# A change to a kernel

A Trainium2 kernel in raw Bass. Each change is traced through the code before it is run; then its result is given, and at the end why.

## The inputs

From the reference program:

~~~python
kernel_name = 'mk_xattn_ffn_d4_seqx_r4_22c72f'
~~~

The reference program's inputs, by name, type and shape:

~~~text
x: float32 [8, 256, 256]
ctx_768: float32 [8, 256, 192]
mask_BxS2_bf1: bool [8, 256]
L0_xattn_Wq: float32 [256, 256]
L0_xattn_Wk: float32 [192, 256]
L0_xattn_Wv: float32 [192, 256]
L0_xattn_Wo: float32 [256, 256]
L0_ffn_Wr: float32 [256, 8]
L0_ffn_W1: float32 [8, 256, 1024]
L0_ffn_W2: float32 [8, 1024, 256]
L1_xattn_Wv: float32 [128, 256]
L1_xattn_bv: float32 [128]
L1_xattn_Wt: float32 [128, 192]
L1_xattn_bt: float32 [128]
L1_ffn_wqkv: float32 [2, 256, 1536]
L1_ffn_q_scale: float32 [2, 64]
L1_ffn_k_scale: float32 [2, 64]
L1_ffn_wo: float32 [2, 512, 256]
L1_ffn_ln_g: float32 [2, 256]
L1_ffn_ln_b: float32 [2, 256]
L1_ffn_w1: float32 [2, 256, 1364]
L1_ffn_b1: float32 [2, 1364]
L1_ffn_w2: float32 [2, 682, 256]
L1_ffn_b2: float32 [2, 256]
L2_xattn_Wq: float32 [256, 256]
L2_xattn_bq: float32 [256]
L2_xattn_Wk: float32 [192, 256]
L2_xattn_bk: float32 [256]
L2_xattn_Wv: float32 [192, 256]
L2_xattn_bv: float32 [256]
L2_xattn_Wo: float32 [256, 256]
L2_xattn_bo: float32 [256]
L2_xattn_scale: float32 [1]
L2_ffn_Wg: float32 [256, 8]
L2_ffn_W1: float32 [8, 256, 1024]
L2_ffn_b1: float32 [8, 1024]
L2_ffn_W2: float32 [8, 1024, 256]
L2_ffn_b2: float32 [8, 256]
L2_ffn_Ws1: float32 [256, 1024]
L2_ffn_bs1: float32 [1024]
L2_ffn_Ws2: float32 [1024, 256]
L2_ffn_bs2: float32 [256]
L3_xattn_Wq: float32 [256, 256]
L3_xattn_Wk: float32 [192, 256]
L3_xattn_Wv: float32 [192, 256]
L3_xattn_Wo: float32 [256, 256]
L3_xattn_bo: float32 [256]
L3_ffn_router_weight: float32 [16, 256]
L3_ffn_router_bias: float32 [16]
L3_ffn_w_gate: float32 [16, 128, 256]
L3_ffn_w_up: float32 [16, 128, 256]
L3_ffn_w_down: float32 [16, 256, 128]
~~~

## The kernel

This version passes the check below. Parts that the changes do not touch are left out, as marked.

~~~python
from contextlib import ExitStack
import numpy as np
import concourse.bass as bass
from concourse import mybir
F32 = mybir.dt.float32
BF16 = mybir.dt.bfloat16
F32R = mybir.dt.float32r
U8, U32, I32 = mybir.dt.uint8, mybir.dt.uint32, mybir.dt.int32
ALU = mybir.AluOpType
ACT = mybir.ActivationFunctionType
AX_X = mybir.AxisListType.X
ds = bass.ds
P = 128
B, S, D = 8, 256, 256
T = B * S
NT = T // P
KD = D // P
DC = 192
KC = [P, DC - P]
GROUP = 512
NG = T // GROUP
TPG = GROUP // P
EPS = 1e-5
HUGE = 1e30
HEADS, HD, SLOT = 16, 16, 32
E, FF = 8, 1024
FC = FF // P
# ... lines 28 to 31 left out
DEPTH, LH, LD, WIN = 2, 8, 64, 128
INNER = LH * LD
HID = int(D * 4 * 2 / 3)
HC_FF = -(-HID // P)
HPAD = HC_FF * P
# ... lines 37 to 50 left out
    def __init__(self, sem, base):
        self.sem, self.base = sem, base
    def __call__(self, n):
        return self.sem, self.base + n
    def spent(self, n):
        self.base += n
class Steps:
    def __init__(self, count, i=0, per=0):
        self.count, self.at, self.n = count, i * per, 0
# ... lines 60 to 69 left out
        self.nc, self.ctx, self.dram, self.counts, self.tensors = nc, ctx, dram, {}, 0
# ... lines 71 to 74 left out
        self.xT = self.sb("xn_T", [P, KD, T])
# ... lines 76 to 80 left out
        self.ones = self.sb("ones", [P, P])
        self.half = self.sb("pow_half", [P, 2, P])
        self.zero = self.sb("zero", [P, 1, D])
        self.ps = ctx.enter_context(nc.psum_tensor("ps", [P, 8, 512], F32))
    def sb(self, name, shape, dt=F32, ctx=None):
        self.tensors += 1
        return (ctx or self.ctx).enter_context(self.nc.sbuf_tensor(f"{name}_{self.tensors}", shape, dt))
    def sig(self, name):
        return self.counts[name]
# ... lines 90 to 93 left out
        def _(dve):
            for name in SIGNALS:
                if name != "set_up":
                    dve.sem_inc(c.sig(name).sem, START)
        @block.sync
        def _(sp):
            for name, dst in (("x", c.x), ("ctxT", c.ctxT), ("ident", c.eye)):
                sp.dma_start(dst[:], c.dram[name]).then_inc(loaded.sem, 16)
            sp.wait_ge(*set_up(4))
            rows = c.dram["rows_in"][0:SLOT_ROWS].rearrange("(a p) d -> p a d", p=P)
            sp.dma_start(rows, c.zero[:].to_broadcast([P, SLOT_ROWS // P, D])).then_inc(c.sig("scratch_zeroed").sem, 16)
            sp.wait_ge(*loaded(48))
        @block.gpsimd
        def _(pool):
            nc.gpsimd.memset(c.ones[:], 1.0).then_inc(set_up.sem, 1)
            nc.gpsimd.memset(c.half[:, 0], 0.5).then_inc(set_up.sem, 1)
            nc.gpsimd.memset(c.half[:, 1], -0.5).then_inc(set_up.sem, 1)
            nc.gpsimd.memset(c.zero[:], 0.0).then_inc(set_up.sem, 1)
            pool.sem_inc(set_up.sem, START)
            pool.wait_ge(*set_up(4))
# ... lines 114 to 119 left out
        def _(sp):
            sp.dma_start(c.dram["out"], c.x[:]).then_inc(stored.sem, 16)
            sp.wait_ge(*stored(16))
# ... lines 123 to 129 left out
    def __init__(self, c, sb, shape):
        self.nc = c.nc
        self.sum, self.diff, self.square, self.scaled, self.mean, self.total = (
            sb("mo_" + n, shape) for n in ("sum", "diff", "square", "scaled", "mean", "total"))
# ... lines 134 to 143 left out
    nc, ctx = c.nc, ExitStack()
    stepped, variance, powered = c.sig("dve_step"), c.sig("variance"), c.sig("powered")
    normed, turned, put = c.sig("normed"), c.sig("turned"), c.sig("xT_put")
    RING = 4
    count = [0]
    with ctx:
        def sb(name, shape):
            return c.sb("ln_" + name, shape, ctx=ctx)
        rstd, var = sb("rstd", [P, NT]), sb("var", [P, NT])
        moments = Moments(c, sb, [P, NT])
        block = ctx.enter_context(nc.Block(no_gpsimd_drain=True))
# ... lines 155 to 170 left out
        def _(pool):
            for n, (lo, hi) in enumerate(NORM_GROUPS):
                pool.wait_ge(*variance(n + 1))
                nc.gpsimd.tensor_tensor(rstd[:, lo:hi], var[:, lo:hi], c.half[:, 1, lo:hi], ALU.pow
                                        ).then_inc(powered.sem, 1)
            pool.wait_ge(*powered(len(NORM_GROUPS)))
        if fetch:
            @block.sync
            def _(sp):
                fetch(sp)
        if transposed:
            @block.tensor
            def _(pe):
                for t in range(NT):
                    if t >= RING:
                        pe.wait_ge(*put(t - RING + 1))
                    pe.wait_ge(*normed(t + 1))
                    for k in range(KD):
                        ins = nc.tensor.transpose(c.ps[:, t % RING, k * P:(k + 1) * P], c.xn[:, t, k * P:(k + 1) * P],
                                                  c.ident[:])
                    ins.then_inc(turned.sem, 1)
            @block.scalar
            def _(act):
                for t in range(NT):
                    act.wait_ge(*turned(t + 1))
                    nc.scalar.copy(c.xT[:, :, t * P:(t + 1) * P],
                                   c.ps[:, t % RING, 0:D].rearrange("p (k t) -> p k t", k=KD)).then_inc(put.sem, 1)
    stepped.spent(count[0])
    for sgn, n in ((variance, len(NORM_GROUPS)), (powered, len(NORM_GROUPS)), (normed, NT)):
# ... lines 200 to 203 left out
def shifted_norm_phase(c, z, zstats, w_in, affine, fetch):
    nc, ctx = c.nc, ExitStack()
# ... lines 206 to 209 left out
    normed, turned, put = c.sig("normed"), c.sig("turned"), c.sig("xT_put")
    RING, H = 4, D // 2
# ... lines 212 to 214 left out
        def sb(name, shape):
            return c.sb("sn_" + name, shape, ctx=ctx)
        half, var = sb("half", [P, 2, NT, 2]), sb("var", [P, NT])
        mr, up, first = sb("mr", [P, 2, NT]), sb("up", [P, 2, NT]), sb("first", [1, B])
        zn = sb("zn", [P, NT, D])
        by_half, by_row = Moments(c, lambda n, s: sb("h" + n, s), [P, NT, 2]), Moments(c, sb, [P, NT])
        block = ctx.enter_context(nc.Block(no_gpsimd_drain=True))
# ... lines 222 to 251 left out
        def _(pool):
            for n, (lo, hi) in enumerate(NORM_GROUPS):
                pool.wait_ge(*variance(n + 1))
                nc.gpsimd.tensor_tensor(mr[:, 1, lo:hi], var[:, lo:hi], c.half[:, 1, lo:hi], ALU.pow
                                        ).then_inc(powered.sem, 1)
            pool.wait_ge(*powered(len(NORM_GROUPS)))
        @block.sync
        def _(sp):
            fetch(sp)
# ... lines 261 to 302 left out
    for sgn, n in ((halves, 1), (shifted, 1), (variance, len(NORM_GROUPS)), (powered, len(NORM_GROUPS)),
                   (raised, len(NORM_GROUPS)), (raised_put, len(NORM_GROUPS)), (normed, NT), (turned, NT), (put, NT),
                   (first_set, 1), (first_made, 1)):
        sgn.spent(n)
def xattn_phase(c, tag, masked=False, scale=0.25, biased=False, scale_in=False):
    nc, ctx, dram = c.nc, ExitStack(), c.dram
# ... lines 309 to 312 left out
    (loaded, mstep, k_proj, k_put, k_rest, q_proj, q_put, q_rest, stepped, variance, powered, normed, turned, x_put, v_proj, v_put, scored, max_put, max_turned, topped, scored_T, exped, weighed, o_put, o_turned, inverted, o_normed, on_turned, on_put, y_done, y_added, bias_added) = (
        c.sig(n) for n in names)
# ... lines 315 to 319 left out
    PAIRS, HALF, CH, HPCH, SLOTS = HEADS // 2, HEADS // 2, 4, 4, 8
# ... lines 321 to 325 left out
    MAX_AT = ROWS_M
    ROWS_S = ROWS_M + 1
    K_LOADS = 6 + 2 * masked
    with ctx:
        def sb(name, shape, dt=F32):
            return c.sb("xa_" + name, shape, dt, ctx)
# ... lines 332 to 352 left out
        block = ctx.enter_context(nc.Block(no_gpsimd_drain=True))
# ... lines 354 to 438 left out
        def _(pe):
# ... lines 440 to 466 left out
            def project_values(b):
# ... lines 468 to 471 left out
                for kt in range(2):
                    at = b * S + kt * P
# ... lines 474 to 611 left out
        def _(act):
# ... lines 613 to 646 left out
            def top_queries(b, half):
                act.wait_ge(*max_sent[half](16 * b + 16))
                for j in range(2):
                    at = 64 * j + MAX_AT
# ... lines 651 to 668 left out
            for j in range(2):
                at = 64 * j + MAX_AT
# ... lines 671 to 724 left out
        def _(dve):
            bank = c.ps[:, W_BANK].rearrange("p (c t) -> p c t", c=KD)
            chain = Steps(stepped)
            def find_moments(n):
# ... lines 729 to 733 left out
                st, at = c.stats[:, lo:hi], (slice(None), slice(lo, hi))
# ... lines 735 to 782 left out
            def maximum(b, h):
                half, col = h // HALF, 4 * (h % 2) + h % HALF // 2
# ... lines 785 to 800 left out
            def add(b):
                dve.wait_ge(*y_done(b + 1))
# ... lines 803 to 851 left out
    for sgn in (variance, powered):
# ... lines 853 to 856 left out
    for sgn in (k_sent, q_sent):
# ... lines 858 to 860 left out
    for par in range(2):
# ... lines 862 to 864 left out
    for sgn, n in ((k_proj, 1), (k_put, 1), (k_rest, 1), (q_proj, 1), (q_put, 1), (q_rest, 1),
                   (normed, 1), (turned, 1), (x_put, 1), (v_proj, 1), (v_put, 1), (scored, HEADS),
                   (max_put, HEADS), (max_turned, 2), (topped, 2), (scored_T, HEADS), (exped, HEADS), (weighed, CH),
                   (o_put, CH), (o_turned, 2), (inverted, 2), (o_normed, 2), (on_turned, 1), (on_put, 1), (y_done, 1),
                   (y_added, 1)):
# ... lines 870 to 889 left out
        ins = nc.tensor.transpose(c.ps[:, lg_bank, t * n:(t + 1) * n], lgT[0:n, t * P:(t + 1) * P],
                                  c.ident[0:n, 0:n])
    ins.then_inc(made.sem, 1)
def softmax_router(c, tag, top, weights, slots, rows_back, firsts, passed=None, shared=None):
    nc, ctx = c.nc, ExitStack()
    loaded, made, copied, step_s = c.sig("weights_in"), c.sig("logits"), c.sig("logitsT_put"), c.sig("dve_step")
    shifted, exped, chosen, counted = c.sig("shifted"), c.sig("exped"), c.sig("chosen"), c.sig("counted")
    with ctx:
        def sb(name, shape):
            return c.sb("ro_" + name, shape, F32, ctx)
        wr, lgT, tri = sb("wr", [P, KD, E]), sb("lgT", [P, T]), sb("tri", [P, E, E])
        upto, edges, own_row = sb("upto", [P, P]), sb("edges", [P, NT - 1]), sb("own_row", [P, NT])
        v, pr, hot = sb("v", [P, NT, E]), sb("pr", [P, NT, E]), sb("hot", [P, 2, NT, E])
        gt, eq, rank = sb("gt", [P, NT, E, E]), sb("eq", [P, NT, E, E]), sb("rank", [P, NT, E])
        m, s = sb("m", [P, NT]), sb("s", [P, NT])
        before, run = sb("before", [P, 2, NT, E]), sb("run", [P, NT, E])
        kept, spare, place = sb("kept", [P, NT]), sb("spare", [P, NT]), sb("place", [P, 2, NT])
        total, over = sb("total", [P, E]), sb("over", [P, E, NT - 1])
        n_tiles, first, less = sb("n_tiles", [P, E]), sb("first", [P, E]), sb("less", [P, E, E])
        count = [0]
        def fetch(sp):
            sp.dma_start(wr[:], c.dram[tag + "wr"]).then_inc(loaded.sem, 16)
            sp.dma_start(upto[:], c.dram["upto"]).then_inc(loaded.sem, 16)
            sp.dma_start(own_row[:], c.dram["own_row"]).then_inc(loaded.sem, 16)
            for dst, name in ((tri, "tri8"), (edges, "tile_edges")):
                sp.dma_start(dst[:], c.dram[name].partition_broadcast(P)).then_inc(loaded.sem, 16)
            if shared:
                shared.fetch(sp)
        norm_phase(c, fetch=fetch)
        block = ctx.enter_context(nc.Block(no_gpsimd_drain=True))
        @block.tensor
# ... lines 921 to 937 stand in the diff
            act.wait_ge(*shifted(1))
            nc.scalar.activation(pr[:].rearrange("p t e -> p (t e)"), v[:].rearrange("p t e -> p (t e)"),
# ... lines 940 to 945 stand in the diff
            per_token = [P, NT, E]
            dve.wait_ge(*made(NG + 1))
            dve.wait_ge(*loaded(80))
            lg = c.ps[:, 6, 0:NT * E].rearrange("p (t e) -> p t e", e=E)
# ... lines 950 to 960 left out
            ins.then_inc(chosen.sem, 1)
            dve.wait_ge(*counted(1))
# ... lines 963 to 1011 left out
            if shared:
                shared.add(dve, 0)
            count[0] = step.n
    step_s.spent(count[0])
    loaded.spent(80)
    made.spent(NG + 1)
# ... lines 1018 to 1026 stand in the diff
    assert parts % 2 == 0
# ... lines 1028 to 1034 stand in the diff
            pool.wait_ge(*zeroed(16))
            for t in range(NT):
# ... lines 1037 to 1047 stand in the diff
            with sp.Fori(0, parts // 2) as i:
                for s in range(2):
# ... lines 1050 to 1063 stand in the diff
                    pe.wait_ge(*put(2 * i + s - 1))
                    for a in range(PART):
                        for k in range(KD):
                            ins = nc.tensor.transpose(c.ps[:, 6 * s + a // 2, (a % 2 * KD + k) * P:(a % 2 * KD + k + 1) * P],
                                                      xg[:, s, a, k * P:(k + 1) * P], c.ident[:])
                    ins.then_inc(turned.sem, 1)
        @block.scalar
# ... lines 1071 to 1076 stand in the diff
                    act.wait_ge(*turned(2 * i + s + 1))
                    nc.scalar.copy(xgT[:, ds((2 * i + s) * PART, PART)].rearrange("p a k t -> p (a k t)"),
                                   c.ps[:, 6 * s:6 * s + 2].rearrange("p b n -> p (b n)")).then_inc(put.sem, 1)
        @block.vector
# ... lines 1081 to 1086 stand in the diff
                    xt = c.x[:, ds(t, 1)].squeeze(1)
                    nc.vector.scalar_tensor_tensor(xt, c.xn[:, ds(t, 1)].squeeze(1), passed[:, ds(t, 1)], xt, ALU.mult,
                                                   ALU.add).then_inc(passing.sem, 1)
    sent.spent(16 * top * NT)
    turned.spent(parts)
    put.spent(parts)
    for par in range(2):
        in_par[par].spent(16 * (parts // 2))
    if shared:
        shared.spent()
# ... lines 1097 to 1138 stand in the diff
            dve.wait_ge(*self.y_done(TPG * g + tt + 1))
# ... lines 1140 to 1151 stand in the diff
    nc, ctx, first = c.nc, ExitStack(), tag == "L0f_"
    top = 1 if first else 2
    tiles = tile_count(top)
    loads = 2 if first else 4
    QUART = NT // 4
    w_in, h_done, h_put = [c.sig("even_expert_in"), c.sig("odd_expert_in")], c.sig("h_done"), c.sig("h_put")
    y_done, y_put, summed = c.sig("y_done"), c.sig("y_put"), c.sig("y_added")
    out_stored, back = c.sig("tile_stored"), [c.sig(f"quarter{q}_back") for q in range(4)]
    with ctx:
        weights = c.sb("weights", [P, top, NT], ctx=ctx)
        slots, rows_back = (c.sb(n, [P, top, NT], U32, ctx) for n in ("slots", "rows_back"))
        firsts = c.sb("firsts", [1, E + 1], I32, ctx)
# ... lines 1164 to 1184 stand in the diff
            return xgT[:, ds(n, 1)].squeeze(1)
        def experts(eng, body, after=None, pairs=(0, E // 2)):
            with eng.Fori(*pairs) as i:
                for par in range(2):
# ... lines 1189 to 1195 left out
        def for_spare_tiles(eng, signals):
            used = eng.value_load(firsts[0:1, E:E + 1], min_val=0, max_val=tiles)
            with eng.Fori(used, tiles):
                for sgn, n in signals:
                    eng.wait_ge(*sgn(used * n))
                    eng.sem_inc(sgn.sem, n)
        @block.sync
        def _(sp):
            def store(n, par, pair, spare=False):
                if not spare:
                    sp.wait_ge(*y_put(n + 1))
# ... lines 1207 to 1211 left out
            experts(sp, store, None, (E // 2 - 1, E // 2))
            with sp.Fori(sp.value_load(firsts[0:1, E:E + 1], min_val=0, max_val=tiles), tiles) as n:
                store(n, 0, 0, spare=True)
        @block.tensor
        def _(pe):
# ... lines 1217 to 1251 stand in the diff
                if first:
                    nc.vector.tensor_copy(y, c.ps[:, 4, 0:D]).then_inc(y_put.sem, 1)
# ... lines 1254 to 1260 stand in the diff
                xt = c.x[:, t]
                for n in range(top):
                    got = xgT[:, t].rearrange("p k t -> p (k t)") if n else c.xn[:, t]
                    if n:
                        dve.wait_ge(*summed(top * t + n))
                    nc.vector.scalar_tensor_tensor(xt, got, weights[:, n, t:t + 1], xt, ALU.mult, ALU.add
                                                   ).then_inc(summed.sem, 1)
                dve.wait_ge(*summed(top * t + top))
# ... lines 1269 to 1274 stand in the diff
                    got = xgT[:, t].rearrange("p k t -> p (k t)") if n else c.xn[:, t]
                    nc.gpsimd.indirect_dma_start(got, None, c.dram["rows_out"][0:tiles * P],
                                                 bass.IndirectOffsetOnAxis(rows_back[:, n, t:t + 1], 0)
                                                 ).then_inc(back[t // QUART].sem, 16)
            for q in range(4):
                pool.wait_ge(*back[q](16 * top * QUART))
    for par in range(2):
# ... lines 1282 to 1289 stand in the diff
    summed.spent(top * NT)
def grouped_router(c, cw, x_lead, x_less, first):
    nc, ctx = c.nc, ExitStack()
    loaded, made, copied, step_s = c.sig("weights_in"), c.sig("logits"), c.sig("logitsT_put"), c.sig("dve_step")
    scored, lead_put, rest_put = c.sig("exped"), c.sig("x_lead_put"), c.sig("x_rest_put")
    n, per = E3, E3 // NGRP3
    with ctx:
        def sb(name, shape):
            return c.sb("gr_" + name, shape, F32, ctx)
        wr, lgT = sb("wr", [P, KD, n]), sb("lgT", [P, T])
        tri4, tri16, bias = sb("tri4", [P, per, per]), sb("tri16", [P, n, n]), sb("bias", [P, 1, n])
        score, choice, hot = sb("score", [P, NT, n]), sb("choice", [P, NT, n]), sb("hot", [P, NT, n])
        gt, eq, rank = sb("gt", [P, NT, n, n]), sb("eq", [P, NT, n, n]), sb("rank", [P, NT, n])
        gs, grank, s = sb("gs", [P, NT, NGRP3]), sb("grank", [P, NT, NGRP3]), sb("s", [P, NT])
        block = ctx.enter_context(nc.Block(no_gpsimd_drain=True))
        count = [0]
        @block.sync
        def _(sp):
            sp.dma_start(wr[:], c.dram["L3f_wr"]).then_inc(loaded.sem, 16)
            sp.dma_start(tri4[:], c.dram["tri4"].partition_broadcast(P)).then_inc(loaded.sem, 16)
            sp.dma_start(tri16[:], c.dram["tri16"].partition_broadcast(P)).then_inc(loaded.sem, 16)
            sp.dma_start(bias[:], c.dram["L3f_bias"].partition_broadcast(P)).then_inc(loaded.sem, 16)
            first["sync"](sp)
        @block.tensor
        def _(pe):
            pe.wait_ge(*loaded(64))
            logits_on_pe(c, pe, wr, lgT, n, made, copied)
            pe.wait_ge(*rest_put(NG))
            first["tensor"](pe)
        @block.scalar
        def _(act):
            for g in range(NG):
                act.wait_ge(*made(g + 1))
                nc.scalar.copy(lgT[0:n, g * GROUP:(g + 1) * GROUP], c.ps[0:n, g % 2, :]).then_inc(copied.sem, 1)
# ... lines 1324 to 1326 left out
            for g in range(NG):
                nc.scalar.copy(x_lead[:, :, g * GROUP:(g + 1) * GROUP], c.xT[:, :, g * GROUP:(g + 1) * GROUP]
                               ).then_inc(lead_put.sem, 1)
            first["scalar"](act)
        @block.gpsimd
        def _(pool):
            for g in range(NG):
                cols = slice(g * GROUP, (g + 1) * GROUP)
                pool.wait_ge(*lead_put(g + 1))
                nc.gpsimd.tensor_tensor(x_less[:, :, cols], c.xT[:, :, cols],
                                        x_lead[:, :, cols].bitcast(F32), ALU.subtract).then_inc(rest_put.sem, 1)
            pool.wait_ge(*rest_put(NG))
            first["gpsimd"](pool)
# ... lines 1340 to 1386 left out
def grouped_experts(c):
    nc, ctx = c.nc, ExitStack()
    w_in = [c.sig("even_expert_in"), c.sig("odd_expert_in")]
    w_lead, w_rest, h_done, gated = c.sig("w_lead_put"), c.sig("w_rest_put"), c.sig("h_done"), c.sig("gated")
    h_put, h_lead, h_rest = c.sig("h_put"), c.sig("h_lead_put"), c.sig("h_rest_put")
    y_done, y_added = c.sig("y_done"), c.sig("y_added")
    UP = KD * I3
    WE = 2 * UP + D
    with ctx:
        cw = c.sb("cw", [P, NT, E3], ctx=ctx)
        xh, xl = (c.sb("ge_" + n, [P, KD, T], F32R, ctx) for n in ("xh", "xl"))
        w = c.sb("ge_w", [P, 2, WE], ctx=ctx)
        wh, wl = (c.sb("ge_" + n, [P, 2, WE], F32R, ctx) for n in ("wh", "wl"))
        def load_two(sp):
            for e in range(2):
                sp.dma_start(w[:, e], c.dram["L3f_w"][e]).then_inc(w_in[e].sem, 16)
        def rise(pe, e, par, g):
            n = e * NG + g
            pe.wait_ge(*h_put(n - 1))
            pe.wait_ge(*w_rest(e + 1))
            cols = slice(g * GROUP, (g + 1) * GROUP)
            for m in range(2):
                for a, (wp, xp) in enumerate(((wh, xh), (wh, xl), (wl, xh))):
                    for k in range(KD):
                        at = m * UP + k * I3
                        ins = nc.tensor.matmul(c.ps[:, 2 * (g % 2) + m, :], wp[:, par, at:at + I3], xp[:, k, cols],
                                               start=(a == 0 and k == 0), stop=(a == 2 and k == KD - 1))
            ins.then_inc(h_done.sem, 1)
        def lead(act, e, par, pair):
# ... lines 1416 to 1419 left out
        def rest(pool, e, par):
            pool.wait_ge(*w_lead(e + 1))
            nc.gpsimd.tensor_tensor(wl[:, par], w[:, par], wh[:, par].bitcast(F32), ALU.subtract
                                    ).then_inc(w_rest.sem, 1)
            if isinstance(e, int) and e == 0:
                pool.wait_ge(*w_rest(1))
# ... lines 1426 to 1429 left out
        hh, hl = (c.sb("ge_" + n, [P, 2, GROUP], F32R, ctx) for n in ("hh", "hl"))
        block = ctx.enter_context(nc.Block(no_gpsimd_drain=True))
# ... lines 1432 to 1443 left out
        def _(sp):
            with sp.Fori(0, E3 // 2 - 1) as i:
                for par in range(2):
                    e = 2 * i + par
                    sp.wait_ge(*w_rest(e + 1))
                    sp.dma_start(w[:, par], c.dram["L3f_w"][ds(e + 2, 1)].squeeze(0)).then_inc(w_in[par].sem, 16)
# ... lines 1450 to 1482 left out
        def _(pool):
            def expert(e, par, more):
                for g in range(NG):
                    pool.wait_ge(*h_lead(e * NG + g + 1))
                    nc.gpsimd.tensor_tensor(hl[:, g % 2], h[:, g % 2], hh[:, g % 2].bitcast(F32), ALU.subtract
                                            ).then_inc(h_rest.sem, 1)
                    if g == 1 and more:
                        rest(pool, e + 1, 1 - par)
            experts(pool, expert)
            pool.wait_ge(*h_rest(NG * E3))
# ... lines 1493 to 1512 left out
    for sgn in w_in:
        sgn.spent(16 * E3 // 2)
    for sgn in (w_lead, w_rest):
        sgn.spent(E3)
    for sgn in (h_done, gated, h_put, h_lead, h_rest):
# ... lines 1518 to 1520 left out
def similarity_phase(c):
    nc, ctx = c.nc, ExitStack()
# ... lines 1523 to 1525 left out
    with ctx:
        def sb(name, shape):
            return c.sb("si_" + name, shape, F32, ctx)
# ... lines 1529 to 1532 left out
        block = ctx.enter_context(nc.Block(no_gpsimd_drain=True))
        H = B // 2
        @block.sync
        def _(sp):
            sp.dma_start(w[:], c.dram["L1x_w"]).then_inc(loaded.sem, 16)
            sp.dma_start(b[:], c.dram["L1x_b"]).then_inc(loaded.sem, 16)
# ... lines 1539 to 1569 left out
        def _(act):
            act.wait_ge(*loaded(32))
            with act.Fori(0, H) as i:
                for s in range(2):
                    act.wait_ge(*projected(2 * i + s + 1))
                    for side in range(2):
                        part = c.ps[:, s, side * S:(side + 1) * S]
                        nc.scalar.activation(vt[:, s, side], part, ACT.Identity, bias=b[:, side:side + 1])
                        ins = nc.scalar.activation(sq[:, s, side * S:(side + 1) * S], part, ACT.Square,
                                                   bias=b[:, side:side + 1])
# ... lines 1580 to 1600 left out
    for sgn in (projected, squared, summed, rooted, dotted, added):
        sgn.spent(B)
def local_projections(c, d, z, qT, kT, v, t1, t2, wqkv, w_in, fetch):
    nc, ctx, dram = c.nc, ExitStack(), c.dram
# ... lines 1605 to 1609 left out
    HALF = LD // 2
    with ctx:
        def sb(name, shape):
            return c.sb("lp_" + name, shape, F32, ctx)
# ... lines 1614 to 1618 left out
        block = ctx.enter_context(nc.Block(no_gpsimd_drain=True))
        SETUP = 6
        @block.sync
        def _(sp):
            sp.dma_start(gain[:], dram["L1f_gain"][d].partition_broadcast(P)).then_inc(loaded.sem, 16)
            sp.dma_start(rope[:], dram["rope"]).then_inc(loaded.sem, 16)
            fetch(sp)
# ... lines 1626 to 1776 left out
    for sgn, n in ((z_staged, 1), (h_turned, 1), (h_put, 1), (qkv_done, 2), (squared, 2), (v_put, 2), (summed, 2),
                   (rooted, 2), (lengthed, 2), (q_rot, 2), (k_rot, 2), (qk_turned, 4), (qk_put, 4)):
        sgn.spent(B * n)
def local_weighing(c, d, z, zstats, qT, kT, v, wo, mask, w, w_in):
    nc, ctx, dram = c.nc, ExitStack(), c.dram
# ... lines 1782 to 1784 left out
     weighed, o_put, y_done, added) = (c.sig(n) for n in names)
# ... lines 1786 to 1788 left out
        def sb(name, shape, dt=F32):
            return c.sb("lw_" + name, shape, dt, ctx)
# ... lines 1791 to 1796 left out
        block = ctx.enter_context(nc.Block(no_gpsimd_drain=True))
# ... lines 1798 to 1804 left out
        def _(sp):
            sp.dma_start(w[:], dram["L1f_w1"][d]).then_inc(w_in.sem, 16)
# ... lines 1807 to 1967 left out
    for sgn, n in ((q_staged, HC), (v_staged, 1), (scored, LH), (topped, LH), (negated, LH), (exped, LH),
                   (inverted, LH), (p_normed, LH), (p_turned, LH), (p_put, LH), (weighed, LH // 2), (o_put, 2),
                   (y_done, 1), (added, 2)):
# ... lines 1971 to 1984 left out
    nc, ctx, dram = c.nc, ExitStack(), c.dram
    loaded, affine_in, joined = c.sig("weights_in"), c.sig("affine_in"), c.sig("x_joined")
    h_done, gated, h_put = c.sig("h_done"), c.sig("gated"), c.sig("h_put")
    y_done, added = c.sig("y_done"), c.sig("y_added")
    with ctx:
        def sb(name, shape):
            return c.sb("lf_" + name, shape, F32, ctx)
        w2 = sb("w2", [P, HC_FF, D])
        b1, b2, affine = sb("b1", [P, 2, HC_FF]), sb("b2", [1, D]), sb("affine", [P, 2, KD])
# ... lines 1994 to 2001 left out
        (xh, xl), (w1h, w1l), (w2h, w2l), (hh, hl) = (
            [c.sb(f"lf_{n}_{part}", shape, F32R, ctx) for part in ("lead", "less")] for n, shape in (
                ("x", [P, KD, T]), ("w1", [P, KD, 2 * HPAD]), ("w2", [P, NH, D]), ("h", [P, NH + 1, GROUP])))
        x_lead, x_rest, w_lead, w_rest, h_lead, h_rest = (c.sig(n) for n in (
            "x_lead_put", "x_rest_put", "w_lead_put", "w_rest_put", "h_lead_put", "h_rest_put"))
        block = ctx.enter_context(nc.Block(no_gpsimd_drain=True))
# ... lines 2008 to 2052 left out
            def lead_x(g):
                cols = slice(g * GROUP, (g + 1) * GROUP)
                nc.scalar.copy(xh[:, :, cols], c.xT[:, :, cols]).then_inc(x_lead.sem, 1)
# ... lines 2056 to 2126 left out
            def _(sp):
                sp.wait_ge(*w_rest(NH))
                sp.dma_start(w1[:], dram["L1f_wqkv"][d + 1]).then_inc(c.sig("local_weights_in").sem, 16)
    w1_in.spent(16)
    loaded.spent(48)
    for sgn in (x_lead, x_rest):
        sgn.spent(NG)
    for sgn in (w_lead, w_rest):
        sgn.spent(NH + 1)
    for sgn in (h_done, gated, h_put, h_lead, h_rest):
# ... lines 2137 to 2145 left out
        w_in, zstats = c.sig("local_weights_in"), c.sb("lo_stats", [P, NT, 2, 2, 3], ctx=ctx)
# ... lines 2147 to 2159 left out
    for tag, w1, w2 in (("L0f_", a["L0_ffn_W1"], a["L0_ffn_W2"]),
                        ("L2f_", a["L2_ffn_W1"], a["L2_ffn_W2"])):
# ... lines 2162 to 2245 left out
def kernel(**inputs):
# ... lines 2247 to 2251 left out
    for name, a in _layouts(inputs).items():
        arrays[f"in_{name}_dram"] = a
        dram[name] = nc.dram_tensor(f"in_{name}_dram", a.shape, _mybir.dt.from_np(a.dtype), kind="ExternalInput").ap()
    out = nc.dram_tensor("out_0_dram", (B, S, D), _mybir.dt.float32, kind="ExternalOutput").ap()
    dram["out"] = out.rearrange("b (t p) d -> p (b t) d", p=P)
    for name, rows in (("rows_in", SLOT_ROWS + T), ("rows_out", SLOT_ROWS)):
        dram[name] = nc.dram_tensor(name, (rows, D), _mybir.dt.float32, kind="Internal").ap()
    for name in ("x_keys", "x_queries"):
        dram[name] = nc.dram_tensor(name, (B, 2 * D, S), _mybir.dt.float32, kind="Internal").ap()
# ... lines 2261 to 2264 left out
~~~

## The check

Each version is built for the chip and then run in the instruction-level simulator with its race detector on. The run must end, and the outputs must be finite and agree with the reference within bounds. A version can fail by a data race, a semaphore race, a deadlock, NaN or inf, wrong values, a read of memory that it has not written, or a refusal by the build. The simulator fills memory that was never written with NaN and refuses most reads of bytes that still belong to an earlier tile.

## Change 1, to the kernel above

~~~diff
--- before.py
+++ after.py
@@ -921,17 +921,20 @@
         def _(pe):
             pe.wait_ge(*loaded(80))
             logits_on_pe(c, pe, wr, lgT, E, made, copied, lg_bank=6)
+            def count_choices():
+                pe.wait_ge(*chosen(1))
+                flat = hot[:, top - 1].rearrange("p t e -> p (t e)")
+                nc.tensor.matmul(c.ps[:, 7, 0:NT * E], upto[:], flat, start=True, stop=True)
+                nc.tensor.matmul(c.ps[:, 7, NT * E:2 * NT * E], c.ones[:], flat, start=True, stop=True
+                                 ).then_inc(counted.sem, 1)
             if shared:
-                shared.rise(pe, 0)
-            pe.wait_ge(*chosen(1))
-            flat = hot[:, top - 1].rearrange("p t e -> p (t e)")
-            nc.tensor.matmul(c.ps[:, 7, 0:NT * E], upto[:], flat, start=True, stop=True)
-            nc.tensor.matmul(c.ps[:, 7, NT * E:2 * NT * E], c.ones[:], flat, start=True, stop=True
-                             ).then_inc(counted.sem, 1)
-            if shared:
-                shared.fall(pe, 0)
+                shared.products(pe, 0, count_choices)
+            else:
+                count_choices()
         @block.scalar
         def _(act):
+            if shared:
+                shared.lead_x(act, 0)
             for g in range(NG):
                 act.wait_ge(*made(g + 1))
                 nc.scalar.copy(lgT[0:E, g * GROUP:(g + 1) * GROUP], c.ps[0:E, g % 2, :]).then_inc(copied.sem, 1)
@@ -940,6 +943,13 @@
                                  ACT.Exp).then_inc(exped.sem, 1)
             if shared:
                 shared.activate(act, 0)
+        if shared:
+            @block.gpsimd
+            def _(pool):
+                shared.rest_x(pool, nc.gpsimd, 0)
+                shared.split_weights(pool)
+                shared.rest(pool, nc.gpsimd, 0)
+                pool.wait_ge(*shared.h_rest(FC))
         @block.vector
         def _(dve):
             step = Steps(step_s)
@@ -1018,9 +1028,11 @@
     copied.spent(NG)
     for sgn in (shifted, exped, chosen, counted):
         sgn.spent(1)
+    if shared:
+        shared.weights_spent()
 def tile_count(top):
     return top * T // P + E - 1
-def dispatch_phase(c, tag, top, slots, passed, xgT, load, shared=None):
+def dispatch_phase(c, tag, top, slots, passed, xgT, xg, load, load_w2, split_first, shared=None):
     nc, ctx = c.nc, ExitStack()
     PART = 4
     parts = -(-tile_count(top) // PART)
@@ -1028,7 +1040,6 @@
     sent, zeroed, in_par = c.sig("rows_sent"), c.sig("scratch_zeroed"), [c.sig("even_part_in"), c.sig("odd_part_in")]
     turned, put, passing = c.sig("turned"), c.sig("xT_put"), c.sig("dve_step")
     with ctx:
-        xg = c.sb("di_rows", [P, 2, PART, D], ctx=ctx)
         block = ctx.enter_context(nc.Block(no_gpsimd_drain=True))
         @block.gpsimd
         def _(pool):
@@ -1037,11 +1048,17 @@
                 for n in range(top):
                     nc.gpsimd.indirect_dma_start(c.dram["rows_in"], bass.IndirectOffsetOnAxis(slots[:, n, t:t + 1], 0),
                                                  c.xn[:, t], None).then_inc(sent.sem, 16)
+            if shared:
+                shared.finish(pool)
+            split_first(pool)
             pool.wait_ge(*sent(16 * top * NT))
         @block.sync
         def _(sp):
-            load(sp, 1, 1)
-            if not shared:
+            if shared:
+                load(sp, 0, 0)
+                load(sp, 1, 1, with_w2=False)
+            else:
+                load(sp, 1, 1)
                 load(sp, 0, 0)
             sp.wait_ge(*sent(16 * top * NT))
             rows = c.dram["rows_in"][0:parts * PART * P].rearrange("(a p) d -> p a d", p=P)
@@ -1050,14 +1067,13 @@
                     sp.wait_ge(*turned(2 * i + s - 1))
                     sp.dma_start(xg[:, s], rows[:, ds((2 * i + s) * PART, PART)]).then_inc(in_par[s].sem, 16)
             if shared:
-                shared.finish(sp)
-                load(sp, 0, 0)
+                sp.wait_ge(*turned(parts))
+                load_w2(sp, 1, 1)
         @block.tensor
         def _(pe):
             if shared:
                 with pe.Fori(1, NG) as g:
-                    shared.rise(pe, g)
-                    shared.fall(pe, g)
+                    shared.products(pe, g)
             with pe.Fori(0, parts // 2) as i:
                 for s in range(2):
                     pe.wait_ge(*in_par[s](16 * i + 16))
@@ -1071,6 +1087,7 @@
         def _(act):
             if shared:
                 with act.Fori(1, NG) as g:
+                    shared.lead_x(act, g)
                     shared.activate(act, g)
             with act.Fori(0, parts // 2) as i:
                 for s in range(2):
@@ -1081,6 +1098,8 @@
         def _(dve):
             if shared:
                 with dve.Fori(1, NG) as g:
+                    shared.rest_x(dve, nc.vector, g)
+                    shared.rest(dve, nc.vector, g)
                     shared.add(dve, g)
             else:
                 with dve.Fori(0, NT) as t:
@@ -1097,42 +1116,86 @@
     else:
         passing.spent(NT)
 class SharedExpert:
-    def __init__(self, c, ctx, w1, w2, b1):
-        self.c, self.w1, self.w2, self.b1 = c, w1, w2, b1
+    RING, LAG = 4, 2
+    def __init__(self, c, ctx, w1, w2, leads, rests):
+        self.c, self.w1, self.w2, (self.lead1, self.lead2), (self.rest1, self.rest2) = c, w1, w2, leads, rests
+        self.b1 = c.sb("sh_b1", [P, FC], ctx=ctx)
         self.b2 = c.sb("sh_b2", [1, D], ctx=ctx)
-        self.h = c.sb("sh_h", [P, FC, GROUP], ctx=ctx)
-        self.w_in = c.sig("shared_in")
+        self.h = c.sb("sh_h", [P, 2, GROUP], ctx=ctx)
+        self.hh, self.hl = (c.sb("sh_" + n, [P, self.RING, GROUP], F32R, ctx) for n in ("hh", "hl"))
+        self.xh, self.xl = (c.sb("sh_" + n, [P, KD, GROUP], F32R, ctx) for n in ("xh", "xl"))
+        self.w_in, self.w_rest = c.sig("shared_in"), c.sig("w_rest_put")
+        self.x_lead, self.x_rest = c.sig("x_lead_put"), c.sig("x_rest_put")
         self.h_done, self.h_put, self.y_done, self.y_added = (c.sig(n) for n in ("h_done", "h_put", "y_done",
                                                                                 "y_added"))
+        self.h_lead, self.h_rest = c.sig("h_lead_put"), c.sig("h_rest_put")
     def fetch(self, sp):
-        for dst, name in ((self.w1, "w1s"), (self.w2, "w2s"), (self.b1, "b1s"), (self.b2[:], "b2s")):
+        for dst, name in ((self.w1, "w1s"), (self.w2, "w2s"), (self.b1[:], "b1s"),
+                          (self.b2[:], "b2s")):
             sp.dma_start(dst, self.c.dram["L2f_" + name]).then_inc(self.w_in.sem, 16)
-    def rise(self, pe, g):
+    def split_weights(self, pool):
+        nc, lead_put = self.c.nc, self.c.sig("w_lead_put")
+        pool.wait_ge(*self.w_in(64))
+        for n, (w, lead, rest) in enumerate(((self.w1, self.lead1, self.rest1), (self.w2, self.lead2, self.rest2))):
+            nc.gpsimd.tensor_copy(lead, w).then_inc(lead_put.sem, 1)
+            pool.wait_ge(*lead_put(n + 1))
+            nc.gpsimd.tensor_tensor(rest, w, lead.bitcast(F32), ALU.subtract).then_inc(self.w_rest.sem, 1)
+    def lead_x(self, act, g):
+        act.wait_ge(*self.h_done(FC * g))
+        self.c.nc.scalar.copy(self.xh[:], self.c.xT[:, :, ds(g * GROUP, GROUP)]).then_inc(self.x_lead.sem, 1)
+    def rest_x(self, eng, nc_eng, g):
+        eng.wait_ge(*self.x_lead(g + 1))
+        nc_eng.tensor_tensor(self.xl[:], self.c.xT[:, :, ds(g * GROUP, GROUP)], self.xh[:].bitcast(F32), ALU.subtract
+                             ).then_inc(self.x_rest.sem, 1)
+    def rise(self, pe, g, f):
         nc, c = self.c.nc, self.c
-        pe.wait_ge(*self.w_in(64))
-        for f in range(FC):
-            pe.wait_ge(*self.h_put(FC * g + max(f - 1, 0)))
+        pe.wait_ge(*self.h_put(FC * g + max(f - 1, 0)))
+        for n, (w, x) in enumerate(((self.lead1, self.xh), (self.lead1, self.xl), (self.rest1, self.xh))):
             for k in range(KD):
-                ins = nc.tensor.matmul(c.ps[:, f % 2, :], self.w1[:, k, f * P:(f + 1) * P],
-                                       c.xT[:, k, ds(g * GROUP, GROUP)], start=(k == 0), stop=(k == KD - 1))
-            ins.then_inc(self.h_done.sem, 1)
-    def fall(self, pe, g):
+                ins = nc.tensor.matmul(c.ps[:, f % 2, :], w[:, k, f * P:(f + 1) * P], x[:, k],
+                                       start=(n == 0 and k == 0), stop=(n == 2 and k == KD - 1))
+        ins.then_inc(self.h_done.sem, 1)
+    def fall(self, pe, g, f):
         nc, c = self.c.nc, self.c
-        pe.wait_ge(*self.h_put(FC * g + FC))
+        pe.wait_ge(*self.h_lead(FC * g + f + 1))
+        pe.wait_ge(*self.h_rest(FC * g + f + 1))
+        for tt in range(TPG):
+            for n, (h, w) in enumerate(((self.hh, self.lead2), (self.hh, self.rest2), (self.hl, self.lead2))):
+                ins = nc.tensor.matmul(c.ps[:, 2 + tt, 0:D], h[:, f % self.RING, tt * P:(tt + 1) * P], w[:, f],
+                                       start=False, stop=(f == FC - 1 and n == 2))
+            if f == FC - 1:
+                ins.then_inc(self.y_done.sem, 1)
+    def products(self, pe, g, between=None):
+        nc, c = self.c.nc, self.c
+        if between:
+            pe.wait_ge(*self.w_rest(2))
+        pe.wait_ge(*self.x_rest(g + 1))
         pe.wait_ge(*self.y_added(TPG * g))
         for tt in range(TPG):
-            out = c.ps[:, 2 + tt, 0:D]
-            nc.tensor.matmul(out, c.ones[0:1, :], self.b2[:], start=True, stop=False)
-            for f in range(FC):
-                ins = nc.tensor.matmul(out, self.h[:, f, tt * P:(tt + 1) * P], self.w2[:, f], start=False,
-                                       stop=(f == FC - 1))
-            ins.then_inc(self.y_done.sem, 1)
+            nc.tensor.matmul(c.ps[:, 2 + tt, 0:D], c.ones[0:1, :], self.b2[:], start=True, stop=False)
+        for f in range(FC + self.LAG):
+            if f < FC:
+                self.rise(pe, g, f)
+            if f == FC // 2 and between:
+                between()
+            if f >= self.LAG:
+                self.fall(pe, g, f - self.LAG)
     def activate(self, act, g):
-        act.wait_ge(*self.w_in(64))
+        nc = self.c.nc
+        if isinstance(g, int):
+            act.wait_ge(*self.w_in(64))
         for f in range(FC):
             act.wait_ge(*self.h_done(FC * g + f + 1))
-            self.c.nc.scalar.activation(self.h[:, f], self.c.ps[:, f % 2, :], ACT.Silu, bias=self.b1[:, f:f + 1]
-                                        ).then_inc(self.h_put.sem, 1)
+            act.wait_ge(*self.h_rest(FC * g + f - 1))
+            nc.scalar.activation(self.h[:, f % 2], self.c.ps[:, f % 2, :], ACT.Silu, bias=self.b1[:, f:f + 1]
+                                 ).then_inc(self.h_put.sem, 1)
+            act.wait_ge(*self.h_put(FC * g + f + 1))
+            nc.scalar.copy(self.hh[:, f % self.RING], self.h[:, f % 2]).then_inc(self.h_lead.sem, 1)
+    def rest(self, eng, nc_eng, g):
+        for f in range(FC):
+            eng.wait_ge(*self.h_lead(FC * g + f + 1))
+            nc_eng.tensor_tensor(self.hl[:, f % self.RING], self.h[:, f % 2],
+                                 self.hh[:, f % self.RING].bitcast(F32), ALU.subtract).then_inc(self.h_rest.sem, 1)
     def add(self, dve, g):
         c = self.c
         for tt in range(TPG):
@@ -1140,12 +1203,17 @@
             xt = c.x[:, ds(g * TPG + tt, 1)].squeeze(1)
             c.nc.vector.scalar_tensor_tensor(xt, c.ps[:, 2 + tt, 0:D], 0.1, xt, ALU.mult, ALU.add
                                              ).then_inc(self.y_added.sem, 1)
-    def finish(self, sp):
-        sp.wait_ge(*self.y_done(TPG * NG))
+    def finish(self, eng):
+        eng.wait_ge(*self.y_done(TPG * NG))
+    def weights_spent(self):
+        self.w_in.spent(64)
+        self.c.sig("w_lead_put").spent(2)
+        self.w_rest.spent(2)
     def spent(self):
-        self.w_in.spent(64)
-        self.h_done.spent(FC * NG)
-        self.h_put.spent(FC * NG)
+        for sgn in (self.x_lead, self.x_rest):
+            sgn.spent(NG)
+        for sgn in (self.h_done, self.h_put, self.h_lead, self.h_rest):
+            sgn.spent(FC * NG)
         self.y_done.spent(TPG * NG)
         self.y_added.spent(TPG * NG)
 def expert_phases(c, tag):
@@ -1164,21 +1232,46 @@
         passed = c.sb("passed", [P, NT], ctx=ctx) if first else None
         w1 = c.sb("ex_w1", [P, 2, KD, FF], ctx=ctx)
         w2 = c.sb("ex_w2", [P, 2, FC, D], ctx=ctx)
+        w2_lead, w2_rest = (c.sb("ex_w2_" + n, [P, 2, FC, D], F32R, ctx) for n in ("lead", "rest"))
         b1 = c.sb("ex_b1", [P, 2, FC], ctx=ctx)
         b2 = c.sb("ex_b2", [P, 2, D], ctx=ctx)
-        shared = None if first else SharedExpert(c, ctx, w1[:, 0], w2[:, 0], b1[:, 0])
+        shared = None if first else SharedExpert(
+            c, ctx, w1[:, 0], w2[:, 0],
+            *((m[:, 1].rearrange("p f d -> p (f d)").rearrange("p (k f) -> p k f", k=KD), m[:, 0])
+              for m in (w2_lead, w2_rest)))
         softmax_router(c, tag, top, weights, slots, rows_back, firsts, passed, shared)
         xgT = c.sb("ex_tiles", [P, tiles + 1, KD, P], ctx=ctx)
-        def load(sp, e, par):
-            parts = [(w1[:, par], "w1"), (w2[:, par], "w2")]
-            parts += [] if first else [(b1[:, par], "b1")]
+        def load_w2(sp, e, par):
+            sp.dma_start(w2[:, par], c.dram[tag + "w2"][ds(e, 1)].squeeze(0)).then_inc(w_in[par].sem, 16)
+        def load(sp, e, par, with_w2=True):
+            parts = [(w1[:, par], "w1")] + ([] if first else [(b1[:, par], "b1")])
             for dst, name in parts:
                 sp.dma_start(dst, c.dram[tag + name][ds(e, 1)].squeeze(0)).then_inc(w_in[par].sem, 16)
+            if with_w2:
+                load_w2(sp, e, par)
             if not first:
                 sp.dma_start(b2[:, par], c.dram[tag + "b2"][ds(e, 1)].squeeze(0).partition_broadcast(P)
                              ).then_inc(w_in[par].sem, 16)
-        dispatch_phase(c, tag, top, slots, passed, xgT, load, shared)
-        h = c.sb("ex_h", [P, FC, P], ctx=ctx)
+        w_lead, w_rest, h_lead, h_rest = (c.sig(n) for n in ("w_lead_put", "w_rest_put", "h_lead_put", "h_rest_put"))
+        CHUNKS = 2
+        PC = FC // CHUNKS
+        def split(pool, e):
+            par = e % 2
+            pool.wait_ge(*w_in[par](16 * loads * (e // 2 + 1)))
+            nc.gpsimd.tensor_copy(w2_lead[:, par], w2[:, par]).then_inc(w_lead.sem, 1)
+            pool.wait_ge(*w_lead(e + 1))
+            nc.gpsimd.tensor_tensor(w2_rest[:, par], w2[:, par], w2_lead[:, par].bitcast(F32), ALU.subtract
+                                    ).then_inc(w_rest.sem, 1)
+        xg = c.sb("di_rows", [P, 2, 4, D], ctx=ctx) if first else w2[:, 1].rearrange("p (s a) d -> p s a d", s=2)
+        dispatch_phase(c, tag, top, slots, passed, xgT, xg, load, load_w2, lambda pool: split(pool, 0), shared)
+        if first:
+            h, hh, hl = (None, *(c.sb("ex_" + n, [P, FC, P], F32R, ctx)[:] for n in ("hh", "hl")))
+        else:
+            h, hh, hl = (m[:, 0:2].rearrange("p a n -> p (a n)").rearrange("p (f t) -> p f t", f=FC)
+                         for m in (shared.h, shared.hh, shared.hl))
+        DONE = CHUNKS if first else FC
+        def risen(f):
+            return c.ps[:, f // PC, f % PC * P:(f % PC + 1) * P] if first else c.ps[:, f % 4, 0:P]
         block = ctx.enter_context(nc.Block(no_gpsimd_drain=True))
         out_rows = c.dram["rows_out"].rearrange("(a p) d -> p a d", p=P)
         def tile_of(n):
@@ -1217,35 +1310,60 @@
             def ffn(n, par, pair):
                 pe.wait_ge(*w_in[par](pair * 16 * loads + 16 * loads))
                 for f in range(FC):
-                    if f >= 4:
+                    if f >= 4 and not first:
                         pe.wait_ge(*h_put(FC * n + f - 3))
                     for k in range(KD):
-                        ins = nc.tensor.matmul(c.ps[:, f % 4, 0:P], w1[:, par, k, f * P:(f + 1) * P],
+                        ins = nc.tensor.matmul(risen(f), w1[:, par, k, f * P:(f + 1) * P],
                                                tile_of(n)[:, k], start=(k == 0), stop=(k == KD - 1))
-                    ins.then_inc(h_done.sem, 1)
+                    if not first or f % PC == PC - 1:
+                        ins.then_inc(h_done.sem, 1)
                 pe.wait_ge(*y_put(n))
-                for f in range(FC):
-                    pe.wait_ge(*h_put(FC * n + f + 1))
-                    ins = nc.tensor.matmul(c.ps[:, 4, 0:D], h[:, f], w2[:, par, f], start=(f == 0),
-                                           stop=(f == FC - 1))
+                pe.wait_ge(*w_rest(2 * pair + par + 1))
+                for half in range(CHUNKS):
+                    pe.wait_ge(*h_lead(CHUNKS * n + half + 1))
+                    for a, (hp, wp) in enumerate(((hh, w2_lead), (hh, w2_rest), (hl, w2_lead))):
+                        if a == 2:
+                            pe.wait_ge(*h_rest(CHUNKS * n + half + 1))
+                        for f in range(half * PC, half * PC + PC):
+                            ins = nc.tensor.matmul(c.ps[:, 4, 0:D], hp[:, f], wp[:, par, f], start=(a == 0 and f == 0),
+                                                   stop=(a == 2 and f == FC - 1))
                 ins.then_inc(y_done.sem, 1)
             experts(pe, ffn)
-            for_spare_tiles(pe, [(h_done, FC), (y_done, 1)])
+            for_spare_tiles(pe, [(h_done, DONE), (y_done, 1)])
         @block.scalar
         def _(act):
             def activate(n, par, pair):
+                if first:
+                    for half in range(CHUNKS):
+                        act.wait_ge(*h_done(CHUNKS * n + half + 1))
+                        nc.scalar.activation(hh[:, half * PC:(half + 1) * PC].rearrange("p f t -> p (f t)"),
+                                             c.ps[:, half, :], ACT.Relu).then_inc(h_lead.sem, 1)
+                    return
                 for f in range(FC):
-                    if not first and f == 0:
+                    if f == 0:
                         act.wait_ge(*w_in[par](pair * 16 * loads + 16 * loads))
                     act.wait_ge(*h_done(FC * n + f + 1))
-                    nc.scalar.activation(h[:, f], c.ps[:, f % 4, 0:P], ACT.Relu if first else ACT.Silu,
-                                         bias=0.0 if first else b1[:, par, f:f + 1]).then_inc(h_put.sem, 1)
+                    nc.scalar.activation(h[:, f], c.ps[:, f % 4, 0:P], ACT.Silu, bias=b1[:, par, f:f + 1]
+                                         ).then_inc(h_put.sem, 1)
+                    if f % PC == PC - 1:
+                        act.wait_ge(*h_put(FC * n + f + 1))
+                        nc.scalar.copy(hh[:, f + 1 - PC:f + 1], h[:, f + 1 - PC:f + 1]).then_inc(h_lead.sem, 1)
             experts(act, activate)
-            for_spare_tiles(act, [(h_put, FC)])
+            for_spare_tiles(act, [(h_lead, CHUNKS)] if first else [(h_put, FC), (h_lead, CHUNKS)])
         @block.vector
         def _(dve):
             def put_out(n, par, pair):
                 y = tile_of(n).rearrange("p k t -> p (k t)")
+                for half in range(CHUNKS):
+                    at = slice(half * PC, (half + 1) * PC)
+                    dve.wait_ge(*h_lead(CHUNKS * n + half + 1))
+                    if first:
+                        ins = nc.vector.scalar_tensor_tensor(
+                            hl[:, at].rearrange("p f t -> p (f t)"), c.ps[:, half, :], 0.0,
+                            hh[:, at].rearrange("p f t -> p (f t)").bitcast(F32), ALU.max, ALU.subtract)
+                    else:
+                        ins = nc.vector.tensor_tensor(hl[:, at], h[:, at], hh[:, at].bitcast(F32), ALU.subtract)
+                    ins.then_inc(h_rest.sem, 1)
                 if not first:
                     dve.wait_ge(*w_in[par](pair * 16 * loads + 16 * loads))
                 dve.wait_ge(*y_done(n + 1))
@@ -1254,7 +1372,7 @@
                 else:
                     nc.vector.tensor_tensor(y, c.ps[:, 4, 0:D], b2[:, par], ALU.add).then_inc(y_put.sem, 1)
             experts(dve, put_out)
-            for_spare_tiles(dve, [(y_put, 1)])
+            for_spare_tiles(dve, [(h_rest, CHUNKS), (y_put, 1)])
             for t in range(NT):
                 if t % QUART == 0:
                     dve.wait_ge(*back[t // QUART](16 * top * QUART))
@@ -1269,6 +1387,8 @@
                 tile_stats(c, t)
         @block.gpsimd
         def _(pool):
+            for e in range(1, E):
+                split(pool, e)
             pool.wait_ge(*out_stored(16 * tiles))
             for t in range(NT):
                 for n in range(top):
@@ -1282,8 +1402,13 @@
         w_in[par].spent(16 * loads * (E // 2))
         back[par].spent(16 * top * QUART)
         back[par + 2].spent(16 * top * QUART)
-    h_done.spent(FC * tiles)
-    h_put.spent(FC * tiles)
+    h_done.spent(DONE * tiles)
+    if not first:
+        h_put.spent(FC * tiles)
+    for sgn in (h_lead, h_rest):
+        sgn.spent(CHUNKS * tiles)
+    for sgn in (w_lead, w_rest):
+        sgn.spent(E)
     y_done.spent(tiles)
     y_put.spent(tiles)
     out_stored.spent(16 * tiles)
~~~

### Trace

1. Hunks in order.
- Router PE: counting becomes `count_choices()` (bank 7), called from `shared.products`. ACT gains `lead_x`. A new Pool body runs `rest_x`, `split_weights`, `rest`. `weights_spent()` is added.
- Dispatch: `xg` is passed in; `load(sp, 0, 0)` moves to the front; `load_w2(sp, 1, 1)` is deferred; `split_first` is on Pool; ACT and DVE do splits for g = 1..3.
- SharedExpert: lead/rest F32R weights, `h` of 2, `hh`/`hl` rings of 4, `xh`/`xl`, banks 0-1 (rise) and 2-5 (fall).
- expert_phases: `w2_lead`/`w2_rest`, `split`, aliases `xg` = `w2[:, 1]` and `h/hh/hl` = shared buffers, chunked signals, new `spent` counts.

2. Space. For the second expert phase the new F32R weights are 2 × 16384 bytes. Shared buffers are 4096 + 8192 + 8192 + 4096 + 4096 = 28672 bytes, and `xgT` is 40 × 1024 = 40960. With w1 and w2 (32768) these make 135168 bytes. `xT` is 16384; `x` and `xn`, judged by their indexing, are 16384 each. The width of `ctxT` and other global tensors stands in omitted lines, so the total cannot be formed. The Trainium skill's SBUF page leaves about 208 KiB per partition. If `ctxT` is also 16 KiB, the total is near 202 KiB, which fits with little room. The first phase has `xgT` of 24 KiB and smaller extras.

3. Aliased shapes. `m[:, 1]` is [P, 8, 256] = 2048 elements, viewed as [P, 2, 1024], which matches `w1[:, 0]`. `m[:, 0]` matches `w2[:, 0]`. `shared.h[:, 0:2]` is 1024 elements, viewed [P, 8, 128]. `xg` from `w2[:, 1]` is [P, 2, 4, 256]. All fit.

4. Router start. ACT `lead_x(0)` waits `h_done(0)`, which is immediate; `xT` was filled by `norm_phase`. Pool waits `x_lead(1)`, writes `xl`, then waits `w_in(64)`, met by four loads of 16. Each lead copy is followed by `pool.wait_ge(*lead_put(n + 1))` before the subtract reads it, which meets the warning about Pool cores. PE waits `w_rest(2)` and `x_rest(1)`; `b2s` is covered because `w_rest` follows `w_in(64)`. Every operand is written before its first read.

5. Can `count_choices` deadlock? PE reaches it after rise(4) and before fall(2). It needs `chosen(1)`. ACT does logits copies and Exp before `activate`, so the choice chain visible here does not need shared products. Some DVE lines between are omitted, but the printed `shared.add` is last. Rise(4) needs `h_put(3)`, and ACT for f = 2 needs `h_rest(1)`, which Pool gives from `h_lead(1)`. No cycle appears. Bank 7 is disjoint from banks 2-5, so the open accumulations keep their bits.

6. Rings. rise(2) writes bank 0 after `h_put(1)`, when activation 0 has read it. Activation f = 2 writes `h[:, 0]` after `h_rest(1)`; that rest followed `h_lead(1)`, so the copy is done too. At f = 0, g = 1, the wait is `h_rest(7)`, so rest f = 6 has left slot 0. At f = 1 it is `h_rest(8)`, covering f = 7.
For `hh` slot 0 at f = 4: ACT waits `h_done(5)`; rise(4) was issued after fall(1), thus after fall(0). The skill's TensorE page says matmuls complete in program order, so slot 0 is free. `hl` follows through `h_lead(5)`. At g = 1, f = 0 all earlier falls precede rise(0). Closed.

7. Banks 2-5. Four groups open at once, each in its own bank, with `start=True` only on the bias. The next group waits `y_added(TPG*g)`. The PSUM page's has_written rule is kept: nothing else clears those banks meanwhile. `y_done` is raised by each tt's last f = 7 product.

8. `xh`/`xl` for g = 1. `act.wait_ge(*self.h_done(FC * g))` gives 8, after the last rise read both. DVE rewrites `xl` only after `x_lead(2)`. DVE order is rest_x, eight rests, add; PE needs x_rest, then h_rest, then raises y_done. ACT's next lead_x needs h_done(16), available before add. No cycle.

9. Early `load(sp, 0, 0)`. It overwrites raw `w1[:, 0]` and `w2[:, 0]` while groups 1-3 run. Those groups read `lead1`, `rest1`, `lead2`, `rest2` and the separate `sh_b1`, not the raw copies. The raw reads ended in the router, where PE waited `w_rest(2)`. Does split(0) overwrite `lead2` too early? Pool first runs `shared.finish(pool)`, waiting `y_done(16)`, after the last product. `lead1` (par 1) is first rewritten by split(1), in the next block. The row sends are issued before `finish`, so SP is not held in a cycle.

10. `xg` in `w2[:, 1]`. `load(sp, 1, 1, with_w2=False)` leaves that half alone and raises 48; `load_w2` after `turned(parts)` raises the last 16, giving 64 = 16 × 4. Parts are 10 for top 2 (39 tiles) and 6 for top 1 (23 tiles), both even. The transposes have read all rows by then. Banks 0-1 are free for transposes because fall waited every `h_lead`.

11. Expert loop, first. Tile 0: f = 0..3 go to bank 0, `h_done` 1; f = 4..7 to bank 1, `h_done` 2. Tile n+1 rises have no explicit wait: does PE overwrite bank 0 under a reader? Before finishing tile n, PE waited `h_lead(2n+2)` and `h_rest(2n+2)`, so both ACT and DVE have read banks 0 and 1. DVE reads bank 0 only after `h_lead`, when ACT has left it, so no PSUM collision. `hl` is max(ps, 0) − hh, the correct remainder. The DVE instruction has one PSUM input and one SBUF input, legal.

12. Expert loop, second. DONE = 8; PE for f ≥ 4 waits `h_put(8n+f-3)`. `h` of tile n+1 is written after `h_done` of n+1, behind PE's `h_rest(2n+2)`. The copy to `hh` waits `h_put(8n+f+1)`, covering its four slices. Accumulation in bank 4 starts at a = 0, f = 0, and stops at a = 2, f = 7, once each.

13. Splits e = 1..7. Split(2) waits `w_in[0](32*loads)`, i.e. the second load. The line issuing that load is omitted; the printed `store` waits `y_put(n + 1)`. If the load follows that store, `y_put` implies `y_done`, which implies PE's `w_rest(e+1)` and its products, so both the raw `w2` and the lead/rest pair are free. Expert 1 needs split(1), which Pool issues before split(2): no cycle.

14. Counts. `weights_spent` advances w_lead/w_rest by 2, then split(0) uses the new base, and E is spent at the end. `h_lead`, `h_rest`: 2 per tile plus spares of CHUNKS, spent `CHUNKS * tiles`. `h_done` spent DONE × tiles; `h_put` is neither raised nor spent for the first phase. SharedExpert spends 4 x leads and 32 h signals. All agree.

15. Precision. Three products of leads and rests follow the printed `rise` in `grouped_experts`, dropping only rest×rest. Pool's `tensor_copy` to F32R must round as a write; the Trainium skill does not say how that write rounds, a small residual doubt.

16. Weighing: no fault is found. The riskiest access is split(0) over `lead2` and the DMA over raw shared weights; `eng.wait_ge(*self.y_done(TPG * NG))` and `pe.wait_ge(*self.w_rest(2))` close them. The remaining risks are SBUF space and the omitted expert load line. The forecast is a pass.

Verdict before the run: it passes the check (chance of passing: 80 in 100).

### Result

The version passed the check. It also gave the right result on a Trainium2 chip.

## Why change 1 passed

A near version failed with a data race:

~~~text
RaceCondition: Single-core race (core 0)
READ(ex_w2_lead_258) without proper synchronization with prior op WRITE(ex_w2_lead_258) which is Pool instruction #484, but this READ is only synchronized with Pool instructions through #451.
Prior Instruction I-14096 :  PL TensorCopy wait:S[even_expert_in]>=192 out=[dt.float32r@ex_w2_lead_258_set:[[4096, 128], [1, 2048]]] in=[dt.float32@ex_w2_257_set:[[4096, 128], [1, 2048]]]  update:S[w_lead_put]++1
[cut]
~~~

From that version to this one:

~~~diff
--- before.py
+++ after.py
@@ -1029,4 +1029,6 @@
     for sgn in (shifted, exped, chosen, counted):
         sgn.spent(1)
+    if shared:
+        shared.weights_spent()
 def tile_count(top):
     return top * T // P + E - 1
@@ -1166,5 +1168,6 @@
     def products(self, pe, g, between=None):
         nc, c = self.c.nc, self.c
-        pe.wait_ge(*self.w_rest(2))
+        if between:
+            pe.wait_ge(*self.w_rest(2))
         pe.wait_ge(*self.x_rest(g + 1))
         pe.wait_ge(*self.y_added(TPG * g))
@@ -1180,5 +1183,6 @@
     def activate(self, act, g):
         nc = self.c.nc
-        act.wait_ge(*self.w_in(64))
+        if isinstance(g, int):
+            act.wait_ge(*self.w_in(64))
         for f in range(FC):
             act.wait_ge(*self.h_done(FC * g + f + 1))
@@ -1202,8 +1206,9 @@
     def finish(self, eng):
         eng.wait_ge(*self.y_done(TPG * NG))
-    def spent(self):
+    def weights_spent(self):
         self.w_in.spent(64)
         self.c.sig("w_lead_put").spent(2)
         self.w_rest.spent(2)
+    def spent(self):
         for sgn in (self.x_lead, self.x_rest):
             sgn.spent(NG)
~~~

The new weakest point is the count base of `w_lead_put` and `w_rest_put`. `split_weights` raises each by 2 in the router, and `split(pool, 0)` then uses both in dispatch, before dispatch's closing calls.

`shared.weights_spent()` at the router's end moves the base by 2. So `pool.wait_ge(*w_lead(e + 1))` with e = 0 asks for the third increment, the copy's own.

In the near version those `spent` calls stood in `spent`, which runs after dispatch. The wait asked for base + 1 where the count was already base + 2, so it held at once. The named write is a Pool copy of 2048 elements into `ex_w2_lead_258`, which fits `split`. Its wait of 192 fits split(0) of the second phase (128 + 64) if `START` adds nothing. The cut reader is likely the subtract that follows. The deciding rule comes from the code's counts: a wait that older increments already meet does not cover a newer one, and the message reports the missing order. The Trainium skill's GPSIMD page says that consecutive Pool instructions are no barrier between Q7 cores. The stale read it measured is between different cores, while the copy and the subtract here cover the same partitions, so what the chip would do with the near version is not shown.

Moving the base needs the two guards. Without `if between:`, groups 1 to 3 would wait for base + 4 on `w_rest`, while split(0) sits behind `finish`. Without `isinstance(g, int)`, ACT would wait for 64 more on `shared_in`, which nothing raises. Either would hang (not run).

The trace in hindsight. Step 14 decided it: "`weights_spent` advances w_lead/w_rest by 2, then split(0) uses the new base". It did not say what a late `spent` would do, and no step tested the guards `if between:` and `isinstance(g, int)`. Step 16 named a different riskiest access, split(0) against the shared products.



Steps 2 and 13 rest on left-out lines. The pass settles that the build found space and that values agree for these inputs; the chip result also came out right, which eases step 15's doubt about the Pool rounding.

To carry over. When a change reuses a counted semaphore in a later block with waits that count from 1 again, check that its base is advanced before the first new wait, and that every older wait on it inside later loops is guarded or dropped.
